# A change to a kernel

A Trainium2 kernel in raw Bass. Each change is traced through the code before it is run; then its result is given, and at the end why.

## The inputs

From the reference program:

~~~python
kernel_name = 'mk_adaln_d1_jaxref_r8_e18a4b'
~~~

The reference program's inputs, by name, type and shape:

~~~text
L0_attn_x: float32 [2, 1024, 256]
L0_attn_Wq: float32 [256, 256]
L0_attn_Wk: float32 [256, 256]
L0_attn_Wv: float32 [256, 256]
L0_attn_Wg1: float32 [256, 16]
L0_attn_Wg2: float32 [16, 256]
L0_attn_bg2: float32 [256]
L0_attn_Wgate: float32 [256, 256]
L0_attn_norm_w: float32 [16]
L0_attn_Wo: float32 [256, 256]
L0_ffn_gate_w: float32 [8, 256]
L0_ffn_expert_fc1: float32 [8, 176, 256]
L0_ffn_expert_fc2: float32 [8, 176, 256]
L0_ffn_expert_proj: float32 [8, 256, 176]
L0_ffn_shared_fc1: float32 [704, 256]
L0_ffn_shared_fc2: float32 [704, 256]
L0_ffn_shared_proj: float32 [256, 704]
L0_ffn_shared_gate_w: float32 [1, 256]
L0_c: float32 [2, 256]
L0_wmod: float32 [256, 1536]
~~~

## The kernel

This version passes the check below. Parts that the changes do not touch are left out, as marked.

~~~python
from contextlib import ExitStack
import concourse.bass as bass
from concourse import mybir
F32 = mybir.dt.float32
U32 = mybir.dt.uint32
I32 = mybir.dt.int32
ALU = mybir.AluOpType
ACT = mybir.ActivationFunctionType
AX_X = mybir.AxisListType.X
P = 128
BATCH, SEQ, HID = 2, 1024, 256
HEADS, HEAD = 16, 16
# ... lines 13 to 16 left out
NE, TOPK, FE, FS = 8, 2, 176, 704
TOK = BATCH * SEQ
KC = HID // P
NTILE = TOK // P
BLK = 512
NBLK = TOK // BLK
BPB = SEQ // BLK
TPB = BLK // P
CPB = BLK // CHUNK
NPAIR = P // 32
FEH = FE // 2
FTS = (FS + P - 1) // P
# ... lines 29 to 34 left out
SH_F = [(f * P, min(P, FS - f * P)) for f in range(FTS)]
def unit_order():
    units = [("MODC", 0, 0)]
    def both(kind, blk):
        units.extend([(kind, blk, 0), (kind, blk, 1)])
    def fill(s, place):
# ... lines 41 to 49 stand in the diff
            both("G", s)
        fill(s, "gates")
        if h >= 0:
            both("HT", h)
        if s < NBLK:
            units.append(("V", s, 0))
        if h >= 0:
            units.append(("RT", h, 0))
# ... lines 58 to 62 left out
        if s < NBLK:
            both("Q", s)
            units.append(("V", s, 1))
            both("KT", s)
        if s + 1 < NBLK:
            both("XT", s + 1)
        if b >= 0:
            units.append(("WO", b, 0))
        if s + 1 < NBLK:
            units.append(("LR", s + 1, 0))
        if b >= 0:
            units.append(("WO", b, 1))
# ... lines 75 to 82 left out
    units.append(("RT", NBLK - 1, 0))
    fill(NBLK, "top2")
    fill(NBLK, "scatter")
    for f in range(FTS):
        units.extend([("SA", NBLK - 1, f), ("SB", NBLK - 1, f)])
    both("SD", NBLK - 1)
    return units
SHARED_PARTS = [(kind, blk, i) for blk in range(NBLK - 1)
                for kind, n in (("U", FTS), ("D", 2)) for i in range(n)]
# ... lines 92 to 101 left out
def adaln_moe(nc, x, cT, wmod, wq, wk, wv, wg1, wg2, bg2, wgate, norm_w, wo,
              router, e_up, e_down, s_up, s_down, out):
    with ExitStack() as ctx:
        def sb(name, shape, dt=F32):
            return ctx.enter_context(nc.sbuf_tensor(name, shape, dt))
        def ps(name, shape):
            return ctx.enter_context(nc.psum_tensor(name, shape, F32))
        def sem(name):
            return ctx.enter_context(nc.semaphore(name))
        xs_dram = nc.dram_tensor("xs_sorted", (XS_ROWS, HID), F32, kind="Internal").ap()
        ys_dram = nc.dram_tensor("ys_sorted", (XS_ROWS, HID), F32, kind="Internal").ap()
        work = [ps("work0", [P, 512]), ps("work1", [P, 512])]
        at_ps = [ps(f"at_ps{j}", [P, 512]) for j in range(NPAIR)]
        o_ps = [ps("o_even", [P, 512]), ps("o_odd", [P, 512])]
        x_sb = sb("x_sb", [P, NTILE, HID])
        xn = sb("xn", [P, TPB, HID])
        xn2 = sb("xn2", [P, TPB, HID])
        h2tok = sb("h2tok", [P, NTILE, HID])
        h2T = sb("h2T", [P, 2, KC, BLK])
        hT = sb("hT", [P, KC, BLK])
        tT = sb("tT", [33, BLK])
        za = sb("za", [P, KC, BLK])
        h2T_of = [h2T[:, 0, :, :], h2T[:, 1, :, :], za[:, :, :], hT[:, :, :]]
        ktok = xn2[:, :, :].rearrange("p t (g c) -> p t g c", g=KC)
        gk = sb("gk", [P, KC, BLK])
        er_pos = sb("er_pos", [P, KC, BLK])
        er_neg = sb("er_neg", [P, KC, BLK])
        arena = sb("arena", [P, 12288])
        taken = [0]
        def part(n):
            taken[0] += n
            assert taken[0] <= 12288
            return arena[:, taken[0] - n:taken[0]]
        qeo = part(KC * BLK * 2).rearrange("p (g c h l) -> p g c h l", g=KC, c=CPB, h=2)
        kh = part(KC * BLK).rearrange("p (g n) -> p g n", g=KC)
        qf = part(KC * BLK).rearrange("p (g n) -> p g n", g=KC)
        vpad = part(TPB * KC * NPAIR * 64).rearrange("p (t r w) -> p t r w", t=TPB, r=KC * NPAIR)
        tst = part(KC * CPB * 32).rearrange("p (g c n) -> p g c n", g=KC, c=CPB)
        atm = part(2 * NPAIR * 512).rearrange("p (a j n) -> p a j n", a=2, j=NPAIR)
        wmod_sb = arena[:, 0:KC * 6 * HID].rearrange("p (k n) -> p k n", k=KC)
        atm_zero = atm[:, 0, 0:2, :].rearrange("p j (t c) -> p (j t) c", c=HID)
        taken[0] = 0
        eup = part(NE * KC * 2 * FE).rearrange("p (e k n) -> p e k n", e=NE, k=KC)
        edn = part(NE * 2 * HID).rearrange("p (e k n) -> p e k n", e=NE, k=2)
        xt = h2tok[:, 0:EGRP, :].rearrange("p (a t) c -> p a t c", t=2)
        xT = part(2 * KC * P).rearrange("p (a n) -> p a n", a=2)
        esil = part(2 * FE).rearrange("p (a n) -> p a n", a=2)
        hTe = part(2 * 2 * P).rearrange("p (a n) -> p a n", a=2)
# ... lines 150 to 154 left out
        kv_in = sb("kv_in", [P, KC, 32, CPB])
        state = sb("state", [P, 2, KC, 32, CPB])
        carry = sb("carry", [P, KC, 32])
        tmask = sb("tmask", [P, KC, CPB, 32])
        sq = sb("sq", [P, 2, 512])
        yT = sb("yT", [P, KC, BLK])
        sg = sb("sg", [P, 2, KC, BLK])
        tmp = sb("tmp", [P, 2, HID])
        hs = sb("hs", [P, FTS, BLK])
        rows = sb("rows", [P, BATCH, 4, HID])
        GA, SB_, CB1, GB = range(4)
        cols = sb("cols", [P, 2, KC, BATCH])
        csb = sb("csb", [P, KC, BATCH])
        csil = sb("csil", [P, KC, BATCH])
        sgn, mag = (sq[:, b, :].rearrange("p (b c) -> p b c", b=BATCH) for b in range(2))
        csil_b = sg[:, 0, 0, :].rearrange("p (k b n) -> p k b n", k=KC, b=BATCH)
        yflat = yT[:, :, :].rearrange("p k n -> p (k n)")
        onehot = yflat[:, 0:256].rearrange("p (k t e) -> p k t e", k=TOPK, t=NTILE)
        picked, dlog, posf = (yflat[:, i:i + P].rearrange("p (t e) -> p t e", t=NTILE) for i in (256, 384, 512))
        tot, incl, base = (yflat[:, i:i + P].rearrange("p (e t) -> p e t", e=NE) for i in (640, 768, 896))
        tge = sg[:, 1, 0, 0:ETILES * NE].rearrange("p (i e) -> p i e", e=NE)
        pprod = sg[:, 1, 1, 0:P].rearrange("p (t e) -> p t e", t=NTILE)
        wq_sb, wk_sb, wv_sb, wgate_sb, wo_sb = (sb(n, [P, KC, HID]) for n in
                                                ("wq_sb", "wk_sb", "wv_sb", "wgate_sb", "wo_sb"))
        wg1_sb = sb("wg1_sb", [P, KC, LOWR])
        wg2_sb = sb("wg2_sb", [33, HID])
# ... lines 181 to 183 left out
        sdn_sb = sb("sdn_sb", [P, FTS, HID])
# ... lines 185 to 195 left out
        mv = sb("mv", [P, 2, TPB, 2])
        lnv = sb("lnv", [P, 2, TPB])
        rstd = sb("rstd", [P, 2, TPB])
        nmr = sb("nmr", [P, 2, TPB])
# ... lines 200 to 209 left out
        resets = sb("resets", [P, BLK])
# ... lines 211 to 222 left out
                   gk[:, :, :].rearrange("p a (t c) -> p (a t) c", t=2)]
        fin = xn
        ld_x = [sem(f"ld_x{i}") for i in range(NBLK)]
        ld_c, ld_mod, ld_wg, ld_wgate, ld_wv, ld_wk, ld_wq, ld_wo, ld_rout, ld_sh, ld_ex = (
            sem(n) for n in ("ld_c", "ld_mod", "ld_wg", "ld_wgate", "ld_wv", "ld_wk", "ld_wq",
# ... lines 228 to 234 stand in the diff
        ln_var, ln_rstd = [sem("ln1_var"), sem("ln2_var")], [sem("ln1_rstd"), sem("ln2_rstd")]
        xn_ready, ht_ready, tt_ready = sem("xn_ready"), sem("ht_ready"), sem("tt_ready")
        zabs_done, zmin_done, zln_done = sem("zabs_done"), sem("zmin_done"), sem("zln_done")
        r_ready, gbase_ready = sem("r_ready"), sem("gbase_ready")
        neg_ready, pos_ready, fac_ready = sem("neg_ready"), sem("pos_ready"), sem("fac_ready")
        sg_ready, v_ready, kh_ready, qeo_ready, qf_ready = (
            sem(n) for n in ("sg_ready", "v_ready", "kh_ready", "qeo_ready", "qf_ready"))
        ktok_ready, kvin_ready, state_ready, decay_ready, tst_ready = (
            sem(n) for n in ("ktok_ready", "kvin_ready", "state_ready", "decay_ready", "tst_ready"))
        at_full, atm_ready, set_used = (sem(n) for n in ("at_full", "atm_ready", "set_used"))
        ms_full = sem("ms_full")
        sq_ready, mln_done, rms_ready, m_ready, y_ready = (
            sem(n) for n in ("sq_ready", "mln_done", "rms_ready", "m_ready", "y_ready"))
        woev_done, x1_ready, h2tok_ready, h2T_ready = (
            sem(n) for n in ("woev_done", "x1_ready", "h2tok_ready", "h2T_ready"))
        logit_ready, sge_ready, sgate_ready = sem("logit_ready"), sem("sge_ready"), sem("sgate_ready")
        silu_done, hs_ready, shev_done = sem("silu_done"), sem("hs_ready"), sem("shev_done")
        picked_ready, rank_full, rank_read, dlog_ready, pexp_ready, posu_ready, texp_ready = (
            sem(n) for n in ("picked_ready", "rank_full", "rank_read", "dlog_ready", "pexp_ready", "posu_ready",
                             "texp_ready"))
        xs_ready, ld_xt, xt_full, xT_ready, up_full, esilu_done, h_ready = (
            sem("xs_ready"), [sem(f"ld_xt{i}") for i in range(XPAIRS)], sem("xt_full"), sem("xT_ready"),
            sem("up_full"), sem("esilu_done"), sem("h_ready"))
        hTp_full, hTe_ready, down_full, y_out, ys_stored = (
            sem("hTp_full"), sem("hTe_ready"), sem("down_full"), sem("y_out"), [sem("ys_st0"), sem("ys_st1")])
        gath = [sem(f"gath{i}") for i in range(4)]
        comb_done, out_stored = sem("comb_done"), [sem(f"out_stored{i}") for i in range(TPB)]
        def released(key):
# ... lines 263 to 269 stand in the diff
                "G": [(sg_ready, 2 * blk + j + 1)],
                "V": [(v_ready, 2 * blk + j + 1)],
                "K": [(kh_ready, 2 * blk + j + 1)],
                "WO": [(woev_done, 2 * blk + j + 1)],
# ... lines 274 to 278 left out
                "SA": [(silu_done, FTS * blk + j + 1)],
                "SB": [(hs_ready, FTS * blk + j + 1)],
                "SD": [(shev_done, 2 * blk + j + 1)],
            }[kind]
        def bank(key):
            return work[TURN[key] % 2]
        def wait_unit(eng, key):
            eng.wait_ge(unit_full, TURN[key] + 1)
# ... lines 287 to 293 left out
            def sync(self):
                self.eng.wait_ge(self.s, self.n)
        block = ctx.enter_context(nc.Block())
        @block.sync
# ... lines 298 to 305 stand in the diff
            for w_sb, w, s in ((wgate_sb, wgate, ld_wgate), (wv_sb, wv, ld_wv), (wk_sb, wk, ld_wk),
                               (wq_sb, wq, ld_wq)):
                sp.dma_start(w_sb[:, :, :], w.rearrange("(k p) n -> p k n", p=P)).then_inc(s, 16)
            for i in range(1, NBLK):
                sp.dma_start(x_sb[:, i * TPB:(i + 1) * TPB, :],
                             x[i * BLK:(i + 1) * BLK, :].rearrange("(t p) c -> p t c", p=P)).then_inc(ld_x[i], 16)
            sp.dma_start(wo_sb[:, :, :], wo.rearrange("(k p) n -> p k n", p=P)).then_inc(ld_wo, 16)
            for h in range(P // HEAD):
                sp.dma_start(nw_sb[h * HEAD:(h + 1) * HEAD, :],
                             norm_w.rearrange("(p a) -> p a", a=1)).then_inc(ld_wo, 16)
            sp.dma_start(rout_sb[:, :, :], router.rearrange("(k p) n -> p k n", p=P)).then_inc(ld_rout, 16)
            sp.dma_start(sup_sb[:, :, :, :].rearrange("p k a f -> p k (a f)"),
                         s_up.rearrange("(k p) n -> p k n", p=P)).then_inc(ld_sh, 16)
            sp.dma_start(sdn_sb[:, 0:FTS - 1, :],
                         s_down[0:(FTS - 1) * P, :].rearrange("(f p) n -> p f n", p=P)).then_inc(ld_sh, 16)
            sp.dma_start(sdn_sb[0:FS - (FTS - 1) * P, FTS - 1, :], s_down[(FTS - 1) * P:FS, :]).then_inc(ld_sh, 16)
            sp.wait_ge(zero_ready, 5)
            for i in range(ETILES // 4):
                sp.dma_start(xs_dram[i * BLK:(i + 1) * BLK, :].rearrange("(t p) c -> p t c", p=P),
                             atm_zero).then_inc(xs_zero, 16)
            sp.wait_ge(set_used, 2 * NBLK)
            for e in range(NE):
                sp.dma_start(eup[:, e, :, :], e_up[e].rearrange("(k p) n -> p k n", p=P)).then_inc(ld_ex, 16)
                sp.dma_start(edn[0:FEH, e, :, :], e_down[e].rearrange("(k p) n -> p k n", p=FEH)).then_inc(ld_ex, 16)
            sp.wait_ge(xs_ready, 16 * TOPK * NTILE)
            def load_pair(q, slot):
                sp.dma_start(xt[:, slot, :, :],
                             xs_dram[bass.ds(q * (2 * P), 2 * P), :].rearrange("(t p) c -> p t c", p=P)
                             ).then_inc(ld_xt[slot], 16)
            def store_pair(q, slot):
                sp.wait_ge(y_out, q * 2 + 2)
                sp.dma_start(ys_dram[bass.ds(q * (2 * P), 2 * P), :].rearrange("(t p) c -> p t c", p=P),
# ... lines 338 to 340 left out
            with sp.Fori(0, ETILES // EGRP - 1) as grp:
                for u in range(XPAIRS):
                    store_pair(grp * XPAIRS + u, u % 2)
                    sp.wait_ge(xt_full, grp * EGRP + 2 * u + 2)
# ... lines 345 to 347 left out
            for t in range(NTILE):
                sp.wait_ge(comb_done, t + 1)
                sp.dma_start(out[t * P:(t + 1) * P, :], fin[:, t % TPB, :]).then_inc(out_stored[t % TPB], 16)
            for s in out_stored:
                sp.wait_ge(s, 16 * (NTILE // TPB))
        @block.gpsimd
        def _(pool):
# ... lines 355 to 392 left out
            for j in range(NPAIR):
                q = slice(32 * j, 32 * j + 32)
                steps.did(g.tensor_scalar(pmask[q, :], bd16[q, 32 * j:32 * j + 32], float(HEAD), None, ALU.mult))
                steps.sync()
            g.tensor_scalar(qsel[:, :], pmask[:, :].rearrange("p (h v) -> p h v", v=HEAD)[:, :, 0], SCALE, None,
                            ALU.mult).then_inc(const_pool, 1)
            def tokens_of_chunks(ap, e):
                return ap.rearrange("p g (t h l) -> p g t h l", t=TPB, h=2)[:, :, :, e, :]
            for s in range(NBLK + 1):
                if s >= 1:
                    b = s - 1
                    for e in range(2):
# ... lines 405 to 408 left out
                        g.tensor_tensor(m, m, tokens_of_chunks(sg[:, b % 2, :, :], e), ALU.mult).then_inc(m_ready, 1)
                if s < NBLK:
# ... lines 411 to 417 left out
                    k = steps.did(g.tensor_tensor(f_all[:, :, :], f_base[:, :, :], f_last[:, :, :], ALU.mult))
# ... lines 419 to 422 left out
                    steps.did(g.tensor_tensor(
                        tmask[:, :, :, :], f_base[:, :, :].unsqueeze(3).broadcast_to([P, KC, CPB, 32]),
                        free_dims(pmask[:, :], [[0, KC], [0, CPB], [1, 32]]), ALU.mult))
# ... lines 426 to 428 left out
                    ins = g.tensor_tensor(
                        tst[:, :, 1:CPB, :], state[:, s % 2, :, :, 0:CPB - 1].rearrange("p g v c -> p g c v"),
                        tmask[:, :, 1:CPB, :], ALU.mult)
                    if not first:
                        steps.did(ins)
                        steps.sync()
                        ins = g.tensor_tensor(tst[:, :, 0, :], state[:, 1 - s % 2, :, :, CPB - 1],
                                              tmask[:, :, 0, :], ALU.mult)
# ... lines 437 to 454 left out
        def shared_act(act, a, blk):
            for f in range(FTS):
                silu_up(act, a, blk, f)
        def silu_up(act, a, blk, f):
# ... lines 459 to 462 left out
            a.activation(hs[0:m, f, :], bank(("SA", blk, f))[0:m, :], ACT.Silu).then_inc(silu_done, 1)
        @block.scalar
        def _(act):
# ... lines 466 to 475 left out
            def rstd_of(which, n, at):
                act.wait_ge(ln_var[which], n)
                steps.did(a.activation(lnv[:, which, :], mv[:, which, :, 1], ACT.Ln, bias=eps_c[:, 0:1]))
                steps.sync()
# ... lines 480 to 488 stand in the diff
                        silu_up(act, a, blk, f)
            def evac_h2T(b):
                for k in range(KC):
                    wait_unit(act, ("HT", b, k))
                    a.activation(h2T_of[b][:, k, :], bank(("HT", b, k))[:, :], ACT.Copy).then_inc(h2T_ready, 1)
            def sgate_exp(b):
                act.wait_ge(logit_ready, b + 1)
                a.activation(sgate_e[:, b * TPB:(b + 1) * TPB], logits[:, b * TPB:(b + 1) * TPB, NE], ACT.Exp,
                             scale=-1.0).then_inc(sge_ready, 1)
            def evac_v(s, jj):
                wait_unit(act, ("V", s, jj))
                for t in range(2):
                    ins = a.activation(free_dims(vpad[:, 2 * jj + t, 0, 0:1], [[64, KC * NPAIR], [48, 2], [1, HEAD]]),
                                       bank(("V", s, jj))[:, t * HID:(t + 1) * HID]
                                       .rearrange("p (r h v) -> p r h v", h=2, v=HEAD), ACT.Copy)
                ins.then_inc(v_ready, 1)
            def evac_xT(s):
                row = s // BPB
                for k in range(KC):
# ... lines 508 to 513 stand in the diff
            def z_abs(s):
                for gr in range(KC):
                    wait_unit(act, ("Z", s, gr))
                    a.activation(za[:, gr, :], bank(("Z", s, gr))[:, :], ACT.Abs).then_inc(zabs_done, 1)
            def softplus(s):
                act.wait_ge(zabs_done, 2 * s + 2)
                steps.did(a.activation(za[:, :, :], za[:, :, :], ACT.Exp, scale=-1.0))
                steps.sync()
                a.activation(za[:, :, :], za[:, :, :], ACT.Ln, bias=1.0).then_inc(zln_done, 1)
            def gate_exps(s):
                for gr in range(KC):
# ... lines 525 to 527 left out
                    a.activation(er_neg[:, gr, :], gk[:, gr, :], ACT.Exp, scale=-1.0 / GATE_NORM).then_inc(neg_ready, 1)
                for gr in range(KC):
                    a.activation(er_pos[:, gr, :], gk[:, gr, :], ACT.Exp, scale=1.0 / GATE_NORM).then_inc(pos_ready, 1)
# ... lines 531 to 533 left out
                a.activation(f_base[:, :, :], gbase[:, :, :], ACT.Exp, scale=1.0 / GATE_NORM).then_inc(fac_ready, 1)
                a.activation(f_last[:, :, :], gk[:, :, :].rearrange("p g (c l) -> p g c l", c=CPB)[:, :, :, CHUNK - 1],
                             ACT.Exp, scale=1.0 / GATE_NORM).then_inc(fac_ready, 1)
# ... lines 537 to 544 left out
            def out_rms(b):
                for e in range(2):
                    act.wait_ge(ms_full, 2 * b + e + 1)
                    a.activation(sq[:, e, :], at_ps[e][:, :], ACT.Ln, bias=eps_c[:, 0:1]).then_inc(mln_done, 1)
                for e in range(2):
                    act.wait_ge(mln_done, 2 * b + e + 1)
                    a.activation(sq[:, e, :], sq[:, e, :], ACT.Exp, scale=-0.5).then_inc(rms_ready, 1)
            act.wait_ge(modc_ready, 2)
            evac_xT(0)
            evac_mod_rows(0, 0)
# ... lines 555 to 562 stand in the diff
                    softplus(s)
                if h >= 0:
                    rstd_of(1, h + 1, h)
                silu_tables()
                if s < NBLK:
                    if s >= 2:
                        act.wait_ge(m_ready, 2 * (s - 1))
                    for gr in range(KC):
                        wait_unit(act, ("G", s, gr))
                        a.activation(sg[:, s % 2, gr, :], bank(("G", s, gr))[:, :], ACT.Silu).then_inc(sg_ready, 1)
# ... lines 573 to 590 left out
                if s < NBLK:
                    gate_exps(s)
                if h >= 0:
                    sgate_exp(h)
                if s + 1 < NBLK:
# ... lines 596 to 601 stand in the diff
                    exp_ln_tables()
                if s < NBLK:
                    evac_v(s, 1)
                    for gr in range(KC):
                        wait_unit(act, ("KT", s, gr))
                        a.activation(ktok[:, :, gr, :], bank(("KT", s, gr))[:, :].rearrange("p (t c) -> p t c", t=TPB),
# ... lines 608 to 614 stand in the diff
            fill(NBLK, "stats")
            fill(NBLK, "ln")
            evac_h2T(NBLK - 1)
            fill(NBLK, "transposed")
            exp_ln_tables()
# ... lines 620 to 624 left out
            a.activation(dtop[:, :, :], dtop[:, :, :], ACT.Copy).then_inc(pexp_ready, 1)
# ... lines 626 to 628 left out
            def evac_rows(i, u):
                act.wait_ge(xt_full, i + 1)
                a.activation(xT[:, u % 2, :], at_ps[u % 2][:, 0:KC * P], ACT.Copy).then_inc(xT_ready, 1)
            def expert_silu(i, u):
                act.wait_ge(up_full, i + 1)
                a.activation(esil[:, u % 2, :], at_ps[2 + u % 2][:, 0:FE], ACT.Silu).then_inc(esilu_done, 1)
# ... lines 635 to 658 left out
        def routing_b(dve, v, steps):
            dve.wait_ge(rank_full, 1)
            te = at_ps[2][:, P:2 * P].rearrange("p (t e) -> p e t", t=NTILE)
            v.tensor_copy(tot[:, :, :], te).then_inc(rank_read, 1)
            dve.wait_ge(rank_read, 1)
            steps.did(v.tensor_tensor_scan(incl[:, :, :].rearrange("p e t -> p (e t)"),
                                           rowreset[:, :, :].rearrange("p e t -> p (e t)"),
                                           tot[:, :, :].rearrange("p e t -> p (e t)"), 0.0, ALU.mult, ALU.add))
# ... lines 667 to 674 left out
            steps.did(v.tensor_tensor_scan(tend[:, :], ones[:, 0:NE], ntl[:, :], 0.0, ALU.mult, ALU.add))
# ... lines 676 to 681 left out
            steps.did(v.tensor_scalar(tstart[:, :], tstart[:, :], float(P), None, ALU.mult))
# ... lines 683 to 686 left out
            v.tensor_tensor(posf[:, :, :], at_ps[2][:, 0:P].rearrange("p (t e) -> p t e", t=NTILE),
                            base[:, :, :].rearrange("p e t -> p t e"), ALU.add).then_inc(rank_read, 1)
            dve.wait_ge(rank_read, 2)
            for k in range(TOPK):
                steps.did(v.tensor_tensor(pprod[:, :, :], onehot[:, k, :, :], posf[:, :, :], ALU.mult))
# ... lines 692 to 700 left out
            steps.did(v.tensor_tensor(pw[:, :, :], pw[:, :, :], prec[:, :].unsqueeze(2).broadcast_to([P, NTILE, TOPK]), ALU.mult))
            steps.sync()
        @block.vector
        def _(dve):
            v = nc.vector
            steps = Steps(dve, dve_step)
            def ln_stats(which, tile0):
                for t in range(TPB):
                    steps.did(v.bn_stats(stats[:, which, t, :], x_sb[:, tile0 + t, :]))
                steps.sync()
                for t in range(TPB - 1):
                    steps.did(v.bn_aggr(mv[:, which, t, :], stats[:, which, t, :]))
                steps.sync()
                v.bn_aggr(mv[:, which, TPB - 1, :], stats[:, which, TPB - 1, :]).then_inc(ln_var[which], 1)
            def ln_rows(which, n, dst, tile0, last_sem):
                dve.wait_ge(ln_rstd[which], n)
                steps.did(v.scalar_tensor_tensor(out=nmr[:, which, :], in0=mv[:, which, :, 0], scalar=-1.0,
                                                 in1=rstd[:, which, :], op0=ALU.mult, op1=ALU.mult))
                steps.sync()
                for t in range(TPB):
                    ins = v.tensor_scalar(dst[:, t, :], x_sb[:, tile0 + t, :], rstd[:, which, t:t + 1],
                                          nmr[:, which, t:t + 1], ALU.mult, ALU.add)
                    if last_sem is not None and t == TPB - 1:
                        ins.then_inc(last_sem, 1)
                    else:
                        steps.did(ins)
# ... lines 727 to 729 left out
            v.tensor_copy(csil_b[:, :, :, :], csil[:, :, :].unsqueeze(3).broadcast_to([P, KC, BATCH, P])).then_inc(csilb_ready, 1)
            ln_rows(0, 1, xn, 0, xn_ready)
            steps.sync()
            wait_unit(dve, ("MODC", 0, 0))
            modc = bank(("MODC", 0, 0))[:, 0:4 * BATCH].rearrange("p (w k b) -> p w k b", w=2, k=KC)
            v.tensor_copy(cols[:, 0, :, :], modc[:, 0, :, :]).then_inc(modc_ready, 1)
            v.tensor_scalar(cols[:, 1, :, :], modc[:, 1, :, :], 1.0, None, ALU.add).then_inc(modc_ready, 1)
            def finish_mod_rows():
                dve.wait_ge(modr_ready, 4)
                for w in (GA, GB):
                    gv = rows[:, :, w, :]
                    steps.did(v.tensor_scalar(sgn[:, :, :], gv, 0.0, 2.0, ALU.is_ge, ALU.mult))
                    steps.did(v.tensor_scalar(mag[:, :, :], gv, -1.0, None, ALU.mult))
                    steps.sync()
                    steps.did(v.tensor_tensor(mag[:, :, :], mag[:, :, :], gv, ALU.max))
                    steps.sync()
                    steps.did(v.tensor_scalar(mag[:, :, :], mag[:, :, :], 0.25, None, ALU.max))
                    steps.sync()
                    steps.did(v.scalar_tensor_tensor(out=gv, in0=sgn[:, :, :], scalar=-1.0, in1=mag[:, :, :],
                                                     op0=ALU.add, op1=ALU.mult))
                    steps.sync()
                steps.did(v.tensor_scalar(rows[:, :, CB1, :], rows[:, :, CB1, :], 1.0, None, ALU.add))
            def scale_wo():
                dve.wait_ge(ld_wo, 16 * 9)
                for k in range(KC):
                    steps.did(v.tensor_scalar(wo_sb[:, k, :], wo_sb[:, k, :], nw_sb[:, 0:1], None, ALU.mult))
                steps.sync()
                v.engine_nop().then_inc(rows_ready, 1)
            def mult_up(blk, f):
                m = SH_F[f][1]
                dve.wait_ge(silu_done, FTS * blk + f + 1)
                wait_unit(dve, ("SB", blk, f))
                v.tensor_tensor(hs[0:m, f, :], bank(("SB", blk, f))[0:m, :], hs[0:m, f, :], ALU.mult).then_inc(hs_ready, 1)
            def add_down(blk, jj, into=None):
                wait_unit(dve, ("SD", blk, jj))
                steps.sync()
                for t in range(2):
                    tile = blk * TPB + 2 * jj + t
                    ins = v.scalar_tensor_tensor(
                        out=tmp[:, t, :], in0=bank(("SD", blk, jj))[:, t * HID:(t + 1) * HID],
                        scalar=sgate[:, tile:tile + 1], in1=rows[:, blk // BPB, GB, :], op0=ALU.mult, op1=ALU.mult)
# ... lines 771 to 776 left out
                xv = x_sb[:, blk * TPB + 2 * jj:blk * TPB + 2 * jj + 2, :]
# ... lines 778 to 784 left out
            def evac_logits(b):
                tl = slice(b * TPB, (b + 1) * TPB)
                wait_unit(dve, ("RT", b, 0))
                v.tensor_copy(logits[:, tl, :], bank(("RT", b, 0))[:, 0:TPB * NROUT].rearrange("p (t e) -> p t e", t=TPB)
# ... lines 789 to 803 left out
            def z_min(s):
# ... lines 805 to 807 left out
                for gr in range(KC):
                    wait_unit(dve, ("Z", s, gr))
                    dve.wait_ge(zabs_done, 2 * s + gr + 1)
                    v.tensor_scalar(gk[:, gr, :], bank(("Z", s, gr))[:, :], 0.0, None, ALU.min).then_inc(zmin_done, 1)
            def log_gate(s, gr):
# ... lines 813 to 821 left out
                v.tensor_tensor_scan(gk[:, gr, :], resets[:, :], gk[:, gr, :], 0.0,
                                     ALU.mult, ALU.add).then_inc(r_ready, 1)
            def mask_scores(n):
                if n >= 2:
                    dve.wait_ge(set_used, n - 1)
                for j in range(NPAIR):
                    dve.wait_ge(at_full, NPAIR * n + j + 1)
                    v.copy_predicated(atm[:, n % 2, j, :], causal[:, :, :].bitcast(U32).rearrange("p r l -> p (r l)"),
                                      at_ps[j][:, :]).then_inc(atm_ready, 1)
            def h2_rows(b):
                ln_rows(1, b + 1, xn2, b * TPB, None)
                steps.sync()
                ht = h2tok[:, b * TPB:(b + 1) * TPB, :]
                bc = [rows[:, b // BPB, w, :].unsqueeze(1).broadcast_to([P, TPB, HID]) for w in (CB1, SB_)]
                steps.did(v.tensor_tensor(xn2[:, :, :], xn2[:, :, :], bc[0], ALU.mult))
                steps.sync()
                v.tensor_tensor(ht, xn2[:, :, :], bc[1], ALU.add).then_inc(h2tok_ready, 1)
            def gated_out(b):
                for e in range(2):
# ... lines 841 to 843 left out
                    v.tensor_tensor(yv, ov, sq[:, e, :].rearrange("p (g t l) -> p g t l", g=KC, t=TPB),
                                    ALU.mult).then_inc(y_ready, 1)
            def add_out(b):
                for jj in range(2):
                    wait_unit(dve, ("WO", b, jj))
                    steps.sync()
                    ga2 = rows[:, b // BPB, GA, :].unsqueeze(1).broadcast_to([P, 2, HID])
                    v.tensor_tensor(tmp[:, :, :], bank(("WO", b, jj))[:, :].rearrange("p (t c) -> p t c", t=2), ga2,
                                    ALU.mult).then_inc(woev_done, 1)
                    dve.wait_ge(woev_done, 2 * b + jj + 1)
                    xv = x_sb[:, b * TPB + 2 * jj:b * TPB + 2 * jj + 2, :]
                    steps.did(v.tensor_tensor(xv, xv, tmp[:, :, :], ALU.add))
                steps.sync()
            def next_state(s):
# ... lines 858 to 861 left out
                for e in range(2):
                    wait_unit(dve, ("KV", s, e))
                    fl = f_last[:, :, :].rearrange("p g (t h) -> p g t h", h=2)[:, :, :, e]
                    v.tensor_tensor(kv_v[:, :, :, e, :], bank(("KV", s, e))[:, 0:256].rearrange("p (g t v) -> p g t v", g=KC, t=TPB),
                                    fl.unsqueeze(3).broadcast_to([P, KC, TPB, 32]), ALU.mult).then_inc(kvin_ready, 1)
                dve.wait_ge(kvin_ready, 2 * s + 2)
                dve.wait_ge(decay_ready, 2 * s + 2)
                if s % BPB:
                    steps.did(v.tensor_tensor(carry[:, :, :], state[:, 1 - s % 2, :, :, CPB - 1],
                                              f_all[:, :, 0:1].broadcast_to([P, KC, 32]), ALU.mult))
# ... lines 872 to 876 left out
                v.tensor_tensor_scan(state[:, s % 2, :, :, :].rearrange("p g v c -> p (g v c)"),
                                     decay[:, :, :, :].rearrange("p g v c -> p (g v c)"),
                                     kv_in[:, :, :, :].rearrange("p g v c -> p (g v c)"), 0.0,
                                     ALU.mult, ALU.add).then_inc(state_ready, 1)
            dve.wait_ge(const_pool, 1)
            z_min(0)
            for s in range(NBLK + 1):
# ... lines 884 to 898 left out
                if h >= 0:
                    evac_logits(h)
                fill(s, "half")
                if s < NBLK:
# ... lines 903 to 910 stand in the diff
                        wait_unit(dve, ("K", s, gr))
                        dve.wait_ge(neg_ready, 2 * s + gr + 1)
                        v.tensor_tensor(kh[:, gr, :], bank(("K", s, gr))[:, :], er_neg[:, gr, :], ALU.mult).then_inc(kh_ready, 1)
                if h >= 0:
                    sgate_of(h)
                if s + 1 < NBLK:
# ... lines 917 to 922 stand in the diff
                        dve.wait_ge(pos_ready, 2 * s + gr + 1)
                        for h_ in range(2):
                            v.scalar_tensor_tensor(
# ... lines 926 to 934 stand in the diff
                if s + 1 < NBLK:
                    z_min(s + 1)
# ... lines 937 to 942 stand in the diff
            h2_rows(NBLK - 1)
            fill(NBLK, "ln")
            fill(NBLK, "transposed")
            evac_logits(NBLK - 1)
# ... lines 947 to 952 left out
            def expert_h(i, u):
                dve.wait_ge(esilu_done, i + 1)
                v.tensor_tensor(esil[:, u % 2, :], at_ps[2 + u % 2][:, FE:2 * FE], esil[:, u % 2, :],
                                ALU.mult).then_inc(h_ready, 1)
# ... lines 957 to 959 left out
            def evac_y(i, u):
                dve.wait_ge(down_full, i + 1)
                v.tensor_copy(yout[:, (u // 2) % 2, u % 2, :], work[u % 2][:, 0:HID]).then_inc(y_out, 1)
# ... lines 963 to 986 left out
            def combine(t):
# ... lines 988 to 993 left out
                steps.did(v.tensor_scalar(y0, y0, pw[:, t, 0:1], None, ALU.mult))
                steps.sync()
                steps.did(v.scalar_tensor_tensor(out=y0, in0=y1, scalar=pw[:, t, 1:2], in1=y0, op0=ALU.mult, op1=ALU.add))
                steps.sync()
                steps.did(v.tensor_tensor(y0, y0, rows[:, t // (NTILE // BATCH), GB, :], ALU.mult))
                steps.sync()
                if last:
                    steps.did(v.tensor_tensor(x_sb[:, t, :], y0, x_sb[:, t, :], ALU.add))
                else:
                    v.tensor_tensor(f, y0, x_sb[:, t, :], ALU.add).then_inc(comb_done, 1)
            for f in range(FTS):
# ... lines 1005 to 1008 left out
            for t in range(2 * (FTS - 1), NTILE - TPB + 2):
# ... lines 1010 to 1017 left out
        def shared_up(pe, t_, begin, blk, f):
# ... lines 1019 to 1021 left out
            for kind, w in (("SA", 0), ("SB", 1)):
                o = begin((kind, blk, f))
# ... lines 1024 to 1026 left out
                ins.then_inc(unit_full, 1)
        def shared_down(pe, t_, begin, blk, jj):
            pe.wait_ge(hs_ready, FTS * (blk + 1))
            o = begin(("SD", blk, jj))
            for t in range(2):
                tk = slice((2 * jj + t) * P, (2 * jj + t + 1) * P)
                for f, (_, m) in enumerate(SH_F):
                    ins = t_.matmul(o[:, t * HID:(t + 1) * HID], hs[0:m, f, tk], sdn_sb[0:m, f, :],
                                    start=(f == 0), stop=(f == FTS - 1))
            ins.then_inc(unit_full, 1)
        @block.tensor
        def _(pe):
            t_ = nc.tensor
            def begin(key):
                n = TURN[key]
                if n >= 2:
                    for s, val in released(UNITS[n - 2]):
                        pe.wait_ge(s, val)
                return bank(key)
            def project(key, w, gr, rhs, rows_=P):
                o = begin(key)
# ... lines 1048 to 1050 left out
                ins.then_inc(unit_full, 1)
            pe.wait_ge(csil_ready, 1)
            pe.wait_ge(ld_mod, 16)
            o = begin(("MODC", 0, 0))
            for w in range(2):
                for h in range(KC):
                    for k in range(KC):
                        c0 = w * HID + h * P
                        ins = t_.matmul(o[:, (w * KC + h) * BATCH:(w * KC + h + 1) * BATCH], wmod_sb[:, k, c0:c0 + P],
                                        csil[:, k, :], start=(k == 0), stop=(k == KC - 1))
# ... lines 1061 to 1071 stand in the diff
                r = slice(32 * j, 32 * j + 32)
                for e in range(2):
                    c = 4 * (n % 2) + 2 * tl + e
                    ins = t_.matmul(at_ps[j][CHUNK * e:CHUNK * (e + 1), q * P:(q + 1) * P],
                                    kh[r, gr, c * CHUNK:(c + 1) * CHUNK],
# ... lines 1077 to 1120 left out
            def fill(s, place):
                for kind, blk, i in FILL.get((s, place), ()):
                    (shared_up if kind == "U" else shared_down)(pe, t_, begin, blk, i)
            def transpose_h2(b):
                pe.wait_ge(h2tok_ready, b + 1)
                for k in range(KC):
                    o = begin(("HT", b, k))
                    for t in range(TPB):
                        ins = t_.transpose(o[:, t * P:(t + 1) * P], h2tok[:, b * TPB + t, k * P:(k + 1) * P], ident[:, :])
                    ins.then_inc(unit_full, 1)
            def router(b):
                pe.wait_ge(h2T_ready, 2 * b + 2)
                o = begin(("RT", b, 0))
# ... lines 1134 to 1137 left out
                ins.then_inc(unit_full, 1)
            def values(s, jj):
                o = begin(("V", s, jj))
                for t in range(2):
                    tk = slice((2 * jj + t) * P, (2 * jj + t + 1) * P)
                    for k in range(KC):
                        ins = t_.matmul(o[:, t * HID:(t + 1) * HID], hT[:, k, tk], wv_sb[:, k, :],
                                        start=(k == 0), stop=(k == KC - 1))
                ins.then_inc(unit_full, 1)
            def transpose_x(s):
                pe.wait_ge(xn_ready, s + 1)
                for k in range(KC):
                    o = begin(("XT", s, k))
                    for t in range(TPB):
                        ins = t_.transpose(o[:, t * P:(t + 1) * P], xn[:, t, k * P:(k + 1) * P], ident[:, :])
                    ins.then_inc(unit_full, 1)
            def low_rank(s):
                pe.wait_ge(ht_ready, 2 * s + 2)
                project(("LR", s, 0), wg1_sb, 0, hT, LOWR)
            def gate_logits(s):
                pe.wait_ge(tt_ready, s + 1)
                for gr in range(KC):
                    o = begin(("Z", s, gr))
                    t_.matmul(o[:, :], wg2_sb[:, gr * P:(gr + 1) * P], tT[:, :], start=True, stop=True).then_inc(unit_full, 1)
            def mean_squares(b):
                for e in range(2):
                    pe.wait_ge(sq_ready, 2 * b + e + 1)
                    t_.matmul(at_ps[e][:, :], bd16[:, :], sq[:, e, :], start=True, stop=True).then_inc(ms_full, 1)
            def key_rows(s):
                for gr in range(KC):
                    o = begin(("KT", s, gr))
# ... lines 1169 to 1171 left out
                    ins.then_inc(unit_full, 1)
            def project_out(b, jj):
# ... lines 1174 to 1176 left out
                o = begin(("WO", b, jj))
                for t in range(2):
                    tk = slice((2 * jj + t) * P, (2 * jj + t + 1) * P)
                    for k in range(KC):
                        ins = t_.matmul(o[:, t * HID:(t + 1) * HID], yT[:, k, tk], wo_sb[:, k, :],
                                        start=(k == 0), stop=(k == KC - 1))
                ins.then_inc(unit_full, 1)
            def key_values(s):
                pe.wait_ge(ktok_ready, 2 * s + 2)
                pe.wait_ge(v_ready, 2 * s + 2)
                for e in range(2):
                    o = begin(("KV", s, e))
# ... lines 1189 to 1196 left out
                                                start=True, stop=True)
                    ins.then_inc(unit_full, 1)
            transpose_x(0)
            mod_rows(0, 0)
            pe.wait_ge(ld_wg, 48)
# ... lines 1202 to 1209 stand in the diff
                    pe.wait_ge(kh_ready, 2 * b + 2)
# ... lines 1211 to 1216 stand in the diff
                        pe.wait_ge(ld_wgate, 16)
                    for gr in range(KC):
                        project(("G", s, gr), wgate_sb, gr, hT)
                fill(s, "gates")
                if b >= 0:
# ... lines 1222 to 1253 left out
                    for gr in range(KC):
                        project(("Q", s, gr), wq_sb, gr, hT)
                    values(s, 1)
                    key_rows(s)
                if s + 1 < NBLK:
# ... lines 1259 to 1268 stand in the diff
                    key_values(s)
            fill(NBLK, "stats")
            fill(NBLK, "ln")
            transpose_h2(NBLK - 1)
            fill(NBLK, "transposed")
# ... lines 1274 to 1277 left out
            t_.matmul(at_ps[2][:, 0:P], tri[:, :], pv, start=True, stop=True)
            t_.matmul(at_ps[2][:, P:2 * P], ones[:, :], pv, start=True, stop=True).then_inc(rank_full, 1)
            fill(NBLK, "scatter")
            def rows_T(i, u):
# ... lines 1282 to 1284 left out
                for k in range(KC):
                    ins = t_.transpose(at_ps[u % 2][:, k * P:(k + 1) * P], xt[:, u // 2, u % 2, k * P:(k + 1) * P],
# ... lines 1287 to 1293 left out
            def up(i, u, e):
                pe.wait_ge(xT_ready, i + 1)
                at_least(pe, h_ready, i, -1)
                for k in range(KC):
                    ins = t_.matmul(at_ps[2 + u % 2][:, 0:2 * FE], xT[:, u % 2, k * P:(k + 1) * P],
# ... lines 1299 to 1306 left out
            def down(i, u, e):
                pe.wait_ge(hTe_ready, i + 1)
                at_least(pe, y_out, i, -1)
                for k in range(2):
                    ins = t_.matmul(work[u % 2][:, 0:HID], hTe[0:FEH, u % 2, k * P:(k + 1) * P],
# ... lines 1312 to 1353 left out
            for f in range(FTS):
                shared_up(pe, t_, begin, NBLK - 1, f)
            for jj in range(2):
                shared_down(pe, t_, begin, NBLK - 1, jj)
def kernel(**inputs):
# ... lines 1359 to 1362 left out
    arrays = {
        "x": v["L0_attn_x"].reshape(TOK, HID),
        "cT": v["L0_c"].reshape(BATCH, KC, P).transpose(2, 1, 0),
        "wmod": np.concatenate([v["L0_wmod"][:, i * HID:(i + 1) * HID] for i in (0, 1, 2, 3, 4, 5)], axis=1),
# ... lines 1367 to 1381 left out
    out = nc.dram_tensor("out_rows", (TOK, HID), F32, kind="ExternalOutput").ap()
    adaln_moe(nc, out=out, **args)
    r = run_bass_kernel_spmd(nc, [data], core_ids=[0])
    return r.results[0]["out_rows"].reshape(BATCH, SEQ, HID)
~~~

## The check

Each version is built for the chip and then run in the instruction-level simulator with its race detector on. The run must end, and the outputs must be finite and agree with the reference within bounds. A version can fail by a data race, a semaphore race, a deadlock, NaN or inf, wrong values, a read of memory that it has not written, or a refusal by the build. The simulator fills memory that was never written with NaN and refuses most reads of bytes that still belong to an earlier tile.

## Change 1, to the kernel above

~~~diff
--- before.py
+++ after.py
@@ -41,9 +41,8 @@
         for part, blk, i in FILL.get((s, place), ()):
             units.extend([("SA", blk, i), ("SB", blk, i)] if part == "U" else [("SD", blk, i)])
     both("XT", 0)
-    units.extend([("MODR", 0, 0), ("LR", 0, 0), ("MODR", 0, 1)])
+    units.append(("LR", 0, 0))
     both("Z", 0)
-    units.extend([("MODR", 1, 0), ("MODR", 1, 1)])
     for s in range(NBLK + 1):
         b, h = s - 1, s - 2
         if s < NBLK:
@@ -228,7 +227,7 @@
                              "ld_wo", "ld_rout", "ld_sh", "ld_ex"))
         xs_zero = sem("xs_zero")
         const_pool, const_dve, zero_ready = sem("const_pool"), sem("const_dve"), sem("zero_ready")
-        unit_full = sem("unit_full")
+        unit_full, modr_full, nmr_ready = sem("unit_full"), sem("modr_full"), sem("nmr_ready")
         dve_step, act_step, pool_step = sem("dve_step"), sem("act_step"), sem("pool_step")
         csil_ready, csilb_ready, modc_ready, modr_ready, rows_ready = (
             sem(n) for n in ("csil_ready", "csilb_ready", "modc_ready", "modr_ready", "rows_ready"))
@@ -263,7 +262,6 @@
             kind, blk, j = key
             return {
                 "MODC": [(modc_ready, 2)],
-                "MODR": [(modr_ready, 2 * blk + j + 1)],
                 "XT": [(ht_ready, 2 * blk + j + 1)],
                 "LR": [(tt_ready, blk + 1)],
                 "Z": [(zabs_done, 2 * blk + j + 1), (zmin_done, 2 * blk + j + 1)],
@@ -298,8 +296,11 @@
         def _(sp):
             sp.dma_start(x_sb[:, 0:TPB, :], x[0:BLK, :].rearrange("(t p) c -> p t c", p=P)).then_inc(ld_x[0], 16)
             sp.dma_start(csb[:, :, :], cT).then_inc(ld_c, 16)
-            sp.dma_start(wmod_sb, wmod.rearrange("(k p) n -> p k n", p=P)).then_inc(ld_mod, 16)
+            sp.dma_start(wmod_sb[:, :, 0:2 * HID], wmod.rearrange("(k p) n -> p k n", p=P)[:, :, 0:2 * HID]
+                         ).then_inc(ld_mod, 16)
             sp.dma_start(wg1_sb[:, :, :], wg1.rearrange("(k p) n -> p k n", p=P)).then_inc(ld_wg, 16)
+            sp.dma_start(wmod_sb[:, :, 2 * HID:6 * HID], wmod.rearrange("(k p) n -> p k n", p=P)[:, :, 2 * HID:6 * HID]
+                         ).then_inc(ld_mod, 16)
             sp.wait_ge(zero_ready, 3)
             sp.dma_start(wg2_sb[0:LOWR, :], wg2).then_inc(ld_wg, 16)
             sp.dma_start(wg2_sb[32:33, :], bg2.rearrange("(a n) -> a n", a=1)).then_inc(ld_wg, 16)
@@ -480,9 +481,9 @@
                 a.activation(rstd[:, which, :], lnv[:, which, :], ACT.Exp, scale=-0.5).then_inc(ln_rstd[which], 1)
             rstd_of(0, 1, 0)
             def evac_mod_rows(b, h):
-                wait_unit(act, ("MODR", b, h))
+                act.wait_ge(modr_full, 2 * b + h + 1)
                 a.activation(rows[:, b, 2 * h:2 * h + 2, :].rearrange("p a n -> p (a n)"),
-                             bank(("MODR", b, h))[:, :], ACT.Copy).then_inc(modr_ready, 1)
+                             at_ps[2 * b + h][:, :], ACT.Copy).then_inc(modr_ready, 1)
             def fill(s, place):
                 for kind, blk, f in FILL.get((s, place), ()):
                     if kind == "U":
@@ -508,6 +509,12 @@
                     wait_unit(act, ("XT", s, k))
                     a.activation(hT[:, k, :], bank(("XT", s, k))[:, :], ACT.Identity,
                                  bias=cols[:, 0, k, row:row + 1], scale=cols[:, 1, k, row:row + 1]).then_inc(ht_ready, 1)
+            def x_rows(s):
+                act.wait_ge(nmr_ready, s)
+                for t in range(TPB):
+                    ins = a.activation(xn[:, t, :], x_sb[:, s * TPB + t, :], ACT.Identity,
+                                       bias=nmr[:, 0, t:t + 1], scale=rstd[:, 0, t:t + 1])
+                ins.then_inc(xn_ready, 1)
             def evac_low_rank(s):
                 wait_unit(act, ("LR", s, 0))
                 a.activation(tT[0:LOWR, :], bank(("LR", s, 0))[0:LOWR, :], ACT.Copy).then_inc(tt_ready, 1)
@@ -555,8 +562,6 @@
             evac_low_rank(0)
             evac_mod_rows(0, 1)
             z_abs(0)
-            evac_mod_rows(1, 0)
-            evac_mod_rows(1, 1)
             for s in range(NBLK + 1):
                 b, h = s - 1, s - 2
                 if s < NBLK:
@@ -596,6 +601,8 @@
                     rstd_of(0, s + 2, 0)
                 if b >= 0:
                     out_rms(b)
+                if s + 1 < NBLK:
+                    x_rows(s + 1)
                 if FILL.get((s, "norm")):
                     silu_tables()
                     fill(s, "norm")
@@ -608,7 +615,11 @@
                                      ACT.Copy).then_inc(ktok_ready, 1)
                 if s + 1 < NBLK:
                     evac_xT(s + 1)
+                    if s == 0:
+                        evac_mod_rows(1, 0)
                     evac_low_rank(s + 1)
+                    if s == 0:
+                        evac_mod_rows(1, 1)
                     z_abs(s + 1)
             rstd_of(1, NBLK, NBLK - 1)
             silu_tables()
@@ -903,8 +914,6 @@
                     log_gate(s, 1)
                 if h >= 0:
                     top_two(h)
-                if s == 0:
-                    finish_mod_rows()
                 fill(s, "second")
                 if s < NBLK:
                     for gr in range(KC):
@@ -917,6 +926,10 @@
                     dve.wait_ge(ld_x[s + 1], 16)
                     ln_stats(0, (s + 1) * TPB)
                 fill(s, "norm")
+                if s + 1 < NBLK:
+                    dve.wait_ge(ln_rstd[0], s + 2)
+                    v.scalar_tensor_tensor(out=nmr[:, 0, :], in0=mv[:, 0, :, 0], scalar=-1.0, in1=rstd[:, 0, :],
+                                           op0=ALU.mult, op1=ALU.mult).then_inc(nmr_ready, 1)
                 if s < NBLK:
                     for gr in range(KC):
                         wait_unit(dve, ("Q", s, gr))
@@ -926,9 +939,6 @@
                                 out=qeo[:, gr, :, h_, :], in0=bank(("Q", s, gr))[:, :].rearrange("p (c l) -> p c l", c=CPB),
                                 scalar=qsel[:, h_:h_ + 1], in1=er_pos[:, gr, :].rearrange("p (c l) -> p c l", c=CPB),
                                 op0=ALU.mult, op1=ALU.mult).then_inc(qeo_ready, 1)
-                if s + 1 < NBLK:
-                    wait_unit(dve, ("XT", s, 1))
-                    ln_rows(0, s + 2, xn, (s + 1) * TPB, xn_ready)
                 if b >= 0:
                     gated_out(b)
                     add_out(b)
@@ -937,6 +947,7 @@
                 if s < NBLK:
                     next_state(s)
                 if s == 0:
+                    finish_mod_rows()
                     scale_wo()
             ln_stats(1, (NBLK - 1) * TPB)
             fill(NBLK, "stats")
@@ -1061,11 +1072,12 @@
             ins.then_inc(unit_full, 1)
             pe.wait_ge(csilb_ready, 1)
             def mod_rows(b, h):
-                o = begin(("MODR", b, h))
+                pe.wait_ge(ld_mod, 32)
+                o = at_ps[2 * b + h]
                 for k in range(KC):
                     ins = t_.matmul(o[:, :], csil_b[:, k, b, :], wmod_sb[:, k, (h + 1) * 512:(h + 2) * 512],
                                     start=(k == 0), stop=(k == KC - 1))
-                ins.then_inc(unit_full, 1)
+                ins.then_inc(modr_full, 1)
             pe.wait_ge(const_pool, 1)
             def score(n, q, j):
                 tl, gr = q // KC, q % KC
@@ -1202,8 +1214,6 @@
             low_rank(0)
             mod_rows(0, 1)
             gate_logits(0)
-            mod_rows(1, 0)
-            mod_rows(1, 1)
             for s in range(NBLK + 1):
                 b, h = s - 1, s - 2
                 if b >= 0:
@@ -1211,6 +1221,8 @@
                     pe.wait_ge(qeo_ready, 4 * b + 4)
                     if b >= 1:
                         pe.wait_ge(mln_done, 2 * b)
+                    else:
+                        pe.wait_ge(modr_ready, 2 * BATCH)
                     scores_first(b)
                 if s < NBLK:
                     if s == 0:
@@ -1259,10 +1271,14 @@
                     transpose_x(s + 1)
                 if b >= 0:
                     project_out(b, 0)
+                else:
+                    mod_rows(1, 0)
                 if s + 1 < NBLK:
                     low_rank(s + 1)
                 if b >= 0:
                     project_out(b, 1)
+                else:
+                    mod_rows(1, 1)
                 if s + 1 < NBLK:
                     gate_logits(s + 1)
                 if s < NBLK:
~~~

### Trace

1. The hunks, in order.
- Unit list: the four MODR entries go, so `TURN` and bank parity shift for later units.
- Semaphores: `modr_full` and `nmr_ready` are added.
- `released`: the MODR entry goes.
- SP: the `wmod_sb` load is split in two DMAs, columns 0:512 and 512:1536 of each k, both incrementing `ld_mod` by 16.
- ACT `evac_mod_rows`: reads `at_ps[2*b+h]` after `modr_full`.
- ACT `x_rows`: new, writes `xn` from `x_sb`, `nmr`, `rstd`.
- ACT schedule: `evac_mod_rows(1, *)` moves to the end of s = 0, and `x_rows(s + 1)` follows `out_rms`.
- DVE: `finish_mod_rows` moves to the end of s = 0, `nmr` is computed alone with `nmr_ready`, and the `ln_rows` call in the loop goes with its XT wait.
- PE: `mod_rows` waits `ld_mod` for 32 and writes `at_ps`. Its batch 1 calls move after `transpose_x(1)` and `low_rank(1)`. A `modr_ready` wait for 4 precedes the first scores.

2. Unit order. After the edit the units start MODC, XT0, XT1, LR, Z0, Z1. PE issues MODC, `transpose_x(0)`, `low_rank(0)`, `gate_logits(0)` with `mod_rows` outside the list. Both sides use the same `TURN`, and `mod_rows` no longer increments `unit_full`. The counts agree: LR is turn 3 and its wait is for 4. This part closes.

3. New PSUM use. `mod_rows(0,0)` takes `at_ps[0]`, (0,1) `at_ps[1]`, (1,0) `at_ps[2]`, (1,1) `at_ps[3]`. Each is [P, 512], one bank, written once with start at k = 0. ACT waits for `modr_full` 1, 2, 3, 4 in that order. Could scores at s = 1 overwrite a bank before ACT has read it? `pe.wait_ge(modr_ready, 2 * BATCH)` needs all four evacuations, which closes it. ACT may read PSUM, and the `rows` destination is fp32 in SBUF.

4. `x_rows`. For s+1 = 1 ACT waits `nmr_ready` for 1. DVE increments it after `ln_rstd[0]` reaches 2, so `mv`, `rstd` and `nmr` are complete. Is `xn` still being read by `transpose_x(0)`? ACT passed `wait_unit` for XT(0,1) in `evac_xT(0)` earlier, and that increment rides on the last transpose. `xn_ready` goes 1 by DVE, then 2 by ACT, and PE waits for 2. For the last trip, s = 2, it is `nmr_ready` 3 and `xn_ready` 4. `nmr` being rewritten at s = 1 comes after `ln_rstd[0]` = 3, made by ACT after later waits that needed XT(1,*). No fault here.

5. Deadlock? At the end of s = 0 ACT goes `evac_xT(1)`, `evac_mod_rows(1,0)`, `evac_low_rank(1)`, `evac_mod_rows(1,1)`, `z_abs(1)`. PE goes `transpose_x(1)`, `mod_rows(1,0)`, `low_rank(1)`, `mod_rows(1,1)`, `gate_logits(1)`. These match. DVE's `z_min(1)` and `next_state(0)` come before `finish_mod_rows`, which waits `modr_ready` for 4, and that wait depends only on PE and ACT steps already in line. No cycle shows.

6. The split DMA. SP issues the first part with `.then_inc(ld_mod, 16)`, then `wg1`, then the second part with `.then_inc(ld_mod, 16)`, and only then `sp.wait_ge(zero_ready, 3)`. Nothing between the two parts waits for the first. PE then has `pe.wait_ge(ld_mod, 16)` before the MODC matmuls, which read `wmod_sb[:, k, c0:c0 + P]`, c0 up to 384, all in the first part. Can 16 be reached without the first part landed? The DMA page of the Trainium skill says that each participating SDMA engine posts its own +1, that engines finish independently, and that two DMAs in flight on one semaphore can satisfy a wait for 16 through the later one's early completions. Say 14 increments from part one and 2 from part two: the wait passes with two engines' partitions missing. So the wait for 16 can be met by different increments.

7. Does any other line order it? `csil_ready` comes from `ld_c`, which is another transfer and semaphore. The later wait for 32 covers the whole sum and is sound, but it comes after MODC. In the rest of the code the loads awaited separately while in flight together have separate semaphores (`ld_x[i]`, `ld_xt[slot]`), and `ld_wg` is awaited at its full 48 and `ld_wo` at 144. The partial wait on `ld_mod` is new and stays open.

8. Lifetime of `wmod_sb` for the late calls. It is arena columns 0:3072. `qeo` is 0:2048 and `kh` is 2048:3072. `mod_rows(1,0)` reads columns 512:1024 and 2048:2560, and (1,1) reads 1024:1536 and 2560:3072. In s = 0 DVE writes `kh[:, gr, :]` after K(0,gr). PE reaches `mod_rows(1,0)` only after later `begin` calls that need `kh_ready` 2, so those weights are already replaced by keys. `qeo` is rewritten in s = 0 as well; the release entry for Q is in lines left out.

9. `csil_b` is `sg[:, 0, 0, :]`, 2*2*128 = 512 columns. ACT writes `sg[:, 0, 0, :]` with the Silu of G(0,0) in s = 0, before `mod_rows(1, *)`. The stationary operand is therefore lost too. The `kh` and `sg` overwrites are ordered by unit releases, so they give finite wrong `rows` for batch 1 on every schedule, seen when outputs are compared.

10. `finish_mod_rows` uses `sgn` and `mag` in `sq`. At the end of s = 0 no `out_rms` has run, and the first one needs scores of block 0 masked by DVE later. It closes.

11. Ranking. Two faults stand. The batch 1 modulation rows are computed from overwritten operands, which would show as wrong values after a complete run. Earlier, at the first matmuls of the kernel, PE's wait for `ld_mod` 16 can be met by a mix of two unordered DMAs. The detector is on during the run and the condition exists in the program's order itself, so the forecast is that the semaphore race is reported first, with wrong values behind it.

Verdict before the run: it fails with a semaphore race (chance of passing: 2 in 100).

### Result

The version failed with a semaphore race.

~~~text
SemaphoreRace: PE (I-2107) waits for semaphore $105 ld_mod >= 16, which can be met by SP (I-54) (incremented it to 16) and also by SP (I-56) (incremented it to 32): on hardware the wait may pass after either.
~~~

## Trying a fix

Steps 6 and 7 found this: PE's MODC wait `ld_mod >= 16` is the message's, and I-54 and I-56 are the two `wmod_sb` parts. The second part needs its own semaphore. Steps 8 and 9's overwritten operands are mended too.

~~~diff
--- before.py
+++ after.py
@@ -229,4 +229,5 @@
         const_pool, const_dve, zero_ready = sem("const_pool"), sem("const_dve"), sem("zero_ready")
         unit_full, modr_full, nmr_ready = sem("unit_full"), sem("modr_full"), sem("nmr_ready")
+        ld_mod2 = sem("ld_mod2")
         dve_step, act_step, pool_step = sem("dve_step"), sem("act_step"), sem("pool_step")
         csil_ready, csilb_ready, modc_ready, modr_ready, rows_ready = (
@@ -301,5 +302,5 @@
             sp.dma_start(wg1_sb[:, :, :], wg1.rearrange("(k p) n -> p k n", p=P)).then_inc(ld_wg, 16)
             sp.dma_start(wmod_sb[:, :, 2 * HID:6 * HID], wmod.rearrange("(k p) n -> p k n", p=P)[:, :, 2 * HID:6 * HID]
-                         ).then_inc(ld_mod, 16)
+                         ).then_inc(ld_mod2, 16)
             sp.wait_ge(zero_ready, 3)
             sp.dma_start(wg2_sb[0:LOWR, :], wg2).then_inc(ld_wg, 16)
@@ -926,9 +927,8 @@
                     dve.wait_ge(ld_x[s + 1], 16)
                     ln_stats(0, (s + 1) * TPB)
-                fill(s, "norm")
-                if s + 1 < NBLK:
                     dve.wait_ge(ln_rstd[0], s + 2)
                     v.scalar_tensor_tensor(out=nmr[:, 0, :], in0=mv[:, 0, :, 0], scalar=-1.0, in1=rstd[:, 0, :],
                                            op0=ALU.mult, op1=ALU.mult).then_inc(nmr_ready, 1)
+                fill(s, "norm")
                 if s < NBLK:
                     for gr in range(KC):
@@ -1073,5 +1073,5 @@
             pe.wait_ge(csilb_ready, 1)
             def mod_rows(b, h):
-                pe.wait_ge(ld_mod, 32)
+                pe.wait_ge(ld_mod2, 16)
                 o = at_ps[2 * b + h]
                 for k in range(KC):
@@ -1215,4 +1215,6 @@
             mod_rows(0, 1)
             gate_logits(0)
+            mod_rows(1, 0)
+            mod_rows(1, 1)
             for s in range(NBLK + 1):
                 b, h = s - 1, s - 2
@@ -1272,12 +1274,8 @@
                 if b >= 0:
                     project_out(b, 0)
-                else:
-                    mod_rows(1, 0)
                 if s + 1 < NBLK:
                     low_rank(s + 1)
                 if b >= 0:
                     project_out(b, 1)
-                else:
-                    mod_rows(1, 1)
                 if s + 1 < NBLK:
                     gate_logits(s + 1)
~~~

Each weight wait has one producer. Batch 1 matmuls now precede G, K and Q of block 0, so their operands survive; `at_ps[2]` and `at_ps[3]` hold results until ACT evacuates them. Computing `nmr` before DVE's `fill(s, "norm")` would remove a cycle through `silu_done` and `x_rows` if the left-out `FILL` lines held a `U` part there. One semaphore is added. Left-out users of `ld_mod`, `at_ps` or `sq` are the remaining risk. Chance of passing: 82 in 100.

The patched version passed the check.

The run confirms the patched version in the simulator, not on a chip: separate semaphores cure the fault. It gives up the late batch 1 matmuls, which undoes that part of the change and restores their operands' lifetime. The `nmr` move guesses at left-out `FILL` lines and was not tested alone, so the cycle is unproven. "Each weight wait has one producer" is false: `pe.wait_ge(ld_wg, 48)` counts three DMAs.

## Why change 1 failed

The deciding rule is on the DMA page of the Trainium skill: each participating engine posts its own +1, so with two DMAs in flight on one semaphore, and nothing that orders the second after that wait or after the first DMA's completion, a wait for 16 does not prove that the first has landed. Before the change one DMA filled all of `wmod_sb` and was the only printed increment of `ld_mod`. On a chip MODC could read partitions not yet loaded and spoil `cols`; the skill reports stale partitions for this pattern on trn2.

The trace in hindsight. The forecast was right, by the real cause. Step 6 decided it, and step 7 ruled out another ordering line. One side remark is false: step 1 says that bank parity shifts for later units. Only LR of block 0 changes bank (turn 4 to 3); its Z units move by two turns and all units after them by four, so they keep their banks. The forecast does not rest on it.

The second fault, in steps 8 and 9, recounts correctly: `wmod_sb` held arena columns 0:3072, `kh` 2048:3072, and `csil_b` the 512 columns of `sg[:, 0, 0, :]`. No run showed it. The patched version lacks it, because the batch 1 matmuls are issued before the G, K and Q units whose results overwrite those operands. Step 8 left the `qeo` timing to hidden lines. The passing run supports steps 3 and 4 in the simulator only; the PE order that step 5 matched against ACT is no longer the one that ran, and DVE's `nmr` now comes before its "norm" fill.

To carry over. When one load is split into two DMAs on the same semaphore, check every wait for the first part's count: unless something orders the second DMA after that wait or after the first DMA's completion, 16 does not prove that the first part landed. When a read is moved later, also recheck who reuses its aliased buffers in between.
